# A change to a kernel

A Trainium2 kernel in raw Bass. Each change is traced through the code before it is run; then its result is given, and at the end why.

## The inputs

From the reference program:

~~~python
kernel_name = 'mk_decoder_postln_d2_seqx_r8_ce7ea5'
~~~

The reference program's inputs, by name, type and shape:

~~~text
x: float32 [4, 256, 256]
ctx_512: float32 [4, 256, 64]
L0_attn_Wqkv: float32 [768, 256]
L0_attn_bqkv: float32 [768]
L0_attn_Wout: float32 [256, 256]
L0_attn_bout: float32 [256]
L0_xattn_W_k: float32 [64, 64]
L0_xattn_b_k: float32 [64]
L0_xattn_ln_gamma: float32 [256]
L0_xattn_ln_beta: float32 [256]
L0_ffn_W_g: float32 [1024, 256]
L0_ffn_W_u: float32 [1024, 256]
L0_ffn_W_d: float32 [256, 1024]
L1_attn_wq: float32 [256, 2048]
L1_attn_bq: float32 [2048]
L1_attn_wkv: float32 [256, 1024]
L1_attn_bkv: float32 [1024]
L1_attn_wo: float32 [2048, 256]
L1_xattn_Wq: float32 [256, 256]
L1_xattn_Wkv_expand: float32 [512, 64]
L1_xattn_Wout: float32 [256, 256]
L1_ffn_gate_w: float32 [16, 256]
L1_ffn_expert_bias: float32 [16]
L1_ffn_w_gate: float32 [16, 128, 256]
L1_ffn_w_up: float32 [16, 128, 256]
L1_ffn_w_down: float32 [16, 256, 128]
L1_ffn_sw_gate: float32 [128, 256]
L1_ffn_sw_up: float32 [128, 256]
L1_ffn_sw_down: float32 [256, 128]
~~~

## The kernel

This version passes the check below. Parts that the changes do not touch are left out, as marked.

~~~python
from contextlib import ExitStack
import numpy as np
import concourse.bass as bass
from concourse import mybir
F32 = mybir.dt.float32
F32R = mybir.dt.float32r
BF16 = mybir.dt.bfloat16
U32 = mybir.dt.uint32
ACT = mybir.ActivationFunctionType
ALU = mybir.AluOpType
AX = mybir.AxisListType
P = 128
B, S, D = 4, 256, 256
TILES = B * S // P
C = D // P
NH, HD = 16, 16
# ... lines 17 to 19 left out
E, I, TOPK = 16, 128, 4
# ... lines 21 to 25 left out
UN = 12
UW = 12
N_P, N_PT = 4, 3
N_E = 4
T_LAG = 13
SH = T_LAG + 2
KQ, KT = 3 * HD, 3 * HD + 1
class Steps:
    def __init__(self, sem):
        self.sem = sem
# ... lines 36 to 50 left out
def build(nc, t, stop=6):
    ctx = ExitStack()
    with ctx:
        def sb(name, shape, dt=F32):
            return ctx.enter_context(nc.sbuf_tensor(name, shape, dt))
        def sem(name):
            return ctx.enter_context(nc.semaphore(name))
        X = sb("X", [P, TILES, D])
# ... lines 59 to 64 left out
        mv = sb("mv", [P, B, 2, 2])
        veps = sb("veps", [P, B, 2])
        rstd = sb("rstd", [P, B, 2])
        mhalf = sb("mhalf", [P, 8])
        wqkv = sb("wqkv", [P, C, 3 * D])
        wout = sb("wout", [P, C, D])
        bqk = sb("bqk", [P, 4])
        bqs = sb("bqs", [P, 2])
        bv = sb("bv", [P, D])
        bout = sb("bout", [P, D])
# ... lines 75 to 81 stand in the diff
        pbuf = sb("pbuf", [P, 2 * N_E, 512])
        prob, probT, pexp = pbuf[:, 0:N_P, :], pbuf[:, N_P:N_P + N_PT, :], pbuf[:, :, :].rearrange("p (n e) k -> p n e k", e=2)
        nmx = sb("nmx", [P, 2, 2, 4, 2])
        mT = sb("mT", [NH, 2, P], F32R)
        ones = sb("ones", [NH, P], F32R)
        ou = sb("ou", [P, 512])
        orv = sb("orv", [P, 16])
        aq = sb("aq", [P, 2, D])
        nmax = sb("nmax", [P, N_P, 4])
        rsum = sb("rsum", [P, N_P, 4])
# ... lines 92 to 132 left out
        top = sb("top", [P, TILES, 8])
        topi = sb("topi", [P, TILES, 8], U32)
        topf = sb("topf", [P, TILES, 8])
        iota = sb("iota", [P, E])
        csum = sb("csum", [P, TILES])
        cinv = sb("cinv", [P, TILES])
        cw = sb("cw", [P, TILES, E + 1])
        cwe = sb("cwe", [P, 2, TILES])
        with ExitStack() as early:
            def sb_early(name, shape, dt=F32):
                return early.enter_context(nc.sbuf_tensor(name, shape, dt))
# ... lines 144 to 148 left out
            vw = sb_early("vw", [P, TILES, DW])
            aw = sb_early("aw", [P, 2, QPG, S], F32R)
        XTr = sb("XTr", [P, 2, C, B * S], F32R)
        hid = sb("hid", [P, 4, 2, 512], F32R)
        wr = sb("wr", [P, 2, 2, 3 * D], F32R)
        sc_ = sb("sc_", [P, TILES, E])
        sel = sb("sel", [P, TILES, E])
        eq = sb("eq", [P, TILES, TOPK, E])
        pick = sb("pick", [P, TILES, E])
        cws = sb("cws", [P, TILES, E])
        stk_flat = stk[:, :, :, :, :].rearrange("p r a h s -> p (r a h s)")
        wo_parts_ = stk_flat[:, 0:2 * QPG * D].rearrange("p (a n) -> p a n", a=2)
# ... lines 161 to 167 stand in the diff
        def bank(name):
            return ctx.enter_context(nc.psum_tensor(name, [P, 512], F32))
        pSS, pTT = (ctx.enter_context(nc.psum_tensor(name, [P, 2, 512], F32)) for name in ("pS", "pTO"))
        pS = [pSS[:, 0, :], pSS[:, 1, :]]
        pT = pTT[:, 0, :]
        pO = [bank("pO0"), pTT[:, 1, :]]
        pG = [bank("pG0"), bank("pG1"), bank("pG2")]
        ld = {k: sem("loaded_" + k) for k in ("x0", "x", "k", "q", "v", "bqk", "bv", "a0", "x1", "ctx", "f", "w", "x2", "e",
                                              "wqk", "wv", "wo", "exp0", "exp1")}
        consts = sem("consts")
        ones_set = [sem(f"stack{r}_ones_set") for r in range(2)]
        vn_zeroed = sem("values_zeroed")
# ... lines 180 to 186 stand in the diff
        passed = {e: sem("passed_" + e) for e in ("dve", "pe", "pool", "sp")}
        score = Steps(sem("score_done"))
        maxed = Steps(sem("max_done"))
        exped = Steps(sem("exp_done"))
        recip = Steps(sem("recip_done"))
        normed = Steps(sem("norm_done"))
        transp = Steps(sem("transpose_done"))
        copied = Steps(sem("probT_done"))
        pved = Steps(sem("pv_done"))
        oread = Steps(sem("out_read"))
# ... lines 197 to 268 left out
        def stack(which, e, rows, b, pr, cols):
            return stk[64 * e:64 * e + rows, slot(b), 0 if which == "q" else 1, pr, cols]
# ... lines 271 to 276 left out
        def slot_uses(sub, b):
            return BATCHES_AT[sub] // 2 + b // 2
        def half_at(sub, b, half):
            return 2 * (BATCHES_AT[sub] + b) + half
        def by_head(ap, kind):
            return ap.rearrange("p (h k) -> p h k", h=4 if kind == "first" else 2)
        FIRST_STEP = -13
        WIDE_AT = 67 + SH
        WIDE_FROM = 83 + SH
        WIDE_READY = 89 + SH
        STEPS_END = {0: WIDE_FROM + 34 if stop > 3 else WIDE_READY, 4: (B - 1) * UN + 23 + SH}
        FRONT_STEPS = 24
# ... lines 289 to 294 stand in the diff
            return None
        def f_unit(o, at):
            return (o - at) // 2 if 0 <= o - at < 8 and (o - at) % 2 == 0 else None
        PASSES = [(0, 0), (1, 0), (0, 1)]
        W_PIECES = ([(ww[:, c * 512 + m * 256:c * 512 + m * 256 + 256], wq_parts[:, :, c, m * 256:m * 256 + 256])
                     for c in range(C) for m in range(2)]
                    + [(ww[:, 1024:1536].rearrange("p (c n) -> p c n", c=C)[:, :, 0:P], wk_parts)])
        WO_PIECES = [(ww[:, 1536 + D * h:1536 + D * (h + 1)], wo_parts_[:, :, D * h:D * (h + 1)]) for h in range(QPG)]
        SECOND_AT = {"first": WIDE_READY - WIDE_FROM, "middle": 0, "last": 0}
        DELAY = {"first": SECOND_AT["first"] - 1, "middle": 0, "last": 0}
# ... lines 305 to 341 left out
        block = ctx.enter_context(nc.Block())
        @block.tensor
        def _(pe):
# ... lines 345 to 365 left out
            def max_scores(sub, b, j):
                half, kind = S_KINDS[j]
                if j % 3 == 0:
                    pe.wait_ge(stacked[slot(b)][half], 64 * (slot_uses(sub, b) + 1))
# ... lines 370 to 383 left out
            def turned_scores(sub, b, j):
                half, kind = T_KINDS[j]
                if j % 3 == 0:
                    pe.wait_ge(m_land[slot(b)][half], 32 * (slot_uses(sub, b) + 1))
# ... lines 388 to 453 left out
            def project(sub, b, what):
# ... lines 455 to 458 left out
                if sub == 4 and b == 0:
                    pe.wait_ge(ld["x2"], 48)
                if sub == 0 and b == 0:
                    pe.wait_ge(ld[what], 16)
# ... lines 463 to 473 left out
            def project_values(sub, b):
                if sub == 0 and b == 0:
                    pe.wait_ge(ld["v"], 16)
# ... lines 477 to 486 left out
            def out_projection(sub, b, wo):
                if sub == 0 and b == 0:
                    pe.wait_ge(ld["a0"], 64)
# ... lines 490 to 496 left out
            def gated_softmax(b, o):
                bs = slice(b * S, (b + 1) * S)
                if o == 18:
                    if b == 0:
                        pe.wait_ge(ld["ctx"], 16)
# ... lines 502 to 508 left out
                if o == 20:
                    pe.wait_ge(x_done[0], b + 1)
                    transpose_batch(X[:, 2 * b:2 * b + 2, :], "x1T", b)
                if o == 22:
                    result(pe, "x1T", b)
                    result(pe, "kv", b)
                    bank, n = take("ctx", b)
# ... lines 516 to 518 left out
                if o == 24:
                    result(pe, "ctx", b)
# ... lines 521 to 525 left out
            def feed_forward(b, o):
# ... lines 527 to 529 left out
                for at, which in ((36, "gate"), (37, "up")):
                    k = f_unit(o, at)
                    if k is not None:
# ... lines 533 to 536 left out
                        bank, n = take(which, b, k)
                        for c in range(C):
                            a = pe.matmul(bank[:, :], qT[:, c, (k // 2) * P:(k // 2 + 1) * P],
                                          sgu[:, 0 if which == "gate" else 1, c, (k % 2) * 512:(k % 2 + 1) * 512],
# ... lines 541 to 559 left out
                    a.then_inc(gfull[n], 1)
            def gate_up(v, q):
                s, half = (q // 2) % 2, q % 2
                pe.wait_ge(e_silu.sem, e_silu.free(v, 2))
                pe.wait_ge(e_h.sem, e_h.free(v, 2))
                for u, bank in ((0, pS[half]), (1, (pT, pG[2])[half])):
                    for m, (pw, px) in enumerate(PASSES * C):
                        c = m // 3
                        o = u * D + c * P
                        a = pe.matmul(bank[:, :], wr[:, s, pw, o:o + P], XTr[:, px, c, half * 512:(half + 1) * 512],
# ... lines 570 to 579 stand in the diff
                    if o == -10:
# ... lines 581 to 586 stand in the diff
                        if o == 6 * half + 7:
                            turn_max(sub, b, half)
                        if o == T_LAG + 6 * half + 9:
                            turn_out(sub, b, half)
                    if o == SH + 15:
                        for half in range(2):
                            result(pe, "oT", sub, b, half)
                        pe.wait_ge(n_inv, 2 * half_at(sub, b, 1) + 2)
                        transpose_batch(aq, "aT", sub, b)
                    if o == SH + 17:
# ... lines 597 to 601 left out
                    if o == LAST_AT[sub] and stop > (3 if sub == 0 else 5):
                        pe.wait_ge(x_done[2 if sub == 0 else 4], b + 1)
                        transpose_batch(X[:, 2 * b:2 * b + 2, :], "last", sub, b)
# ... lines 605 to 610 left out
                if sub == 0 and stop > 3 and WIDE_AT <= s < WIDE_AT + QPG + 2:
                    n = s - WIDE_AT
                    if n == 0:
# ... lines 614 to 617 left out
                        pe.wait_ge(ld["wv"], 48)
                    bank, g = take("wide", n)
                    project_wide(bank, 0, n).then_inc(gfull[g], 1)
            def stream(sub, start):
                for s in range(start, STEPS_END[sub]):
                    at = pair(sub, s)
                    if at is not None:
                        if sub == 0 and s == 0:
                            pe.wait_ge(consts, 10)
                        if sub == 4 and s == 0:
                            pe.wait_ge(exped.sem, exped.done(G * UW - 1))
                        max_scores(sub, *at)
                    at = pair(sub, s - T_LAG)
                    if at is not None:
                        if sub == 4 and s == T_LAG:
                            pe.wait_ge(copied.sem, copied.done(G * UW - 1))
                            pe.wait_ge(oread.sem, oread.done(G * 8 - 1))
                        turned_scores(sub, *at)
                    at = pair(sub, s - T_LAG - 6)
                    if at is not None and at[1] % 3 == 0:
                        weighted_values(sub, at[0], at[1] // 3)
                    if sub == 0 and stop > 3 and s >= WIDE_FROM:
                        wide_step("first", 0, s - WIDE_FROM)
                    background(sub, s)
            def wide_step(phase, g, k):
                u0, o0 = g * UW, g * 8
                if k == 0:
                    for m in range(QPG + 2):
                        if phase == "first":
                            result(pe, "wide", m)
                        elif m >= QPG:
# ... lines 649 to 684 left out
                for what, m in wide_projection(phase, k):
# ... lines 686 to 691 left out
                    if m == QPG + 1:
                        pe.wait_ge(ld["wv"], g * 48 + (48 if what == "second" else 96))
                    bank, n = take_wide(what, m)
                    project_wide(bank, 1 if what == "second" else 0, m).then_inc(gfull[n], 1)
            def project_wide(bank, half, n):
                if n <= QPG:
                    for m, (pw, px) in enumerate(PASSES * C):
                        c = m // 3
                        w = wq_parts[:, pw, c, n * P:(n + 1) * P] if n < QPG else wk_parts[:, pw, c, :]
# ... lines 701 to 711 left out
            stream(0, FIRST_STEP)
            if stop > 3:
# ... lines 714 to 719 left out
                for k in range(WIDE_STEPS["last"]):
                    wide_step("last", G - 1, k)
                    if k >= FRONT_STEPS + FIRST_STEP and stop > 4:
                        background(4, k - FRONT_STEPS)
            if stop > 4:
                stream(4, WIDE_STEPS["last"] - FRONT_STEPS)
            if stop > 5:
                pe.wait_ge(ld["e"], 32)
# ... lines 728 to 756 left out
                            pe.wait_ge(down_parts, i * 4 + (q + 2))
                        down(i * 4 + q, q)
                pe.wait_ge(down_parts, 2 * E + 2)
                for q in range(2):
                    down(2 * E + q, q)
        @block.sync
        def _(sp):
            def load(dst, src, key):
                sp.dma_start(dst, src).then_inc(ld[key], 16)
            def store_stacks(sub, b):
# ... lines 767 to 775 stand in the diff
                             qr[:, b % 2, :, :, :].bitcast(F32).rearrange("p m x s -> p m (x s)")).then_inc(q_out[b % 2], 16)
            def ones_row(b):
                sp.wait_ge(consts, 8)
                for e in range(2):
                    sp.dma_start(stk[64 * e + KQ:64 * e + KT, slot(b), 1, :, :].bitcast(F32)
                                 .rearrange("p h (t k) -> p (h t) k", t=2), ones[:, :].bitcast(F32)).then_inc(ones_set[slot(b)], 16)
            def load_stacks(sub, b, half):
                n = BATCHES_AT[sub] + b
                if b >= 2:
                    sp.wait_ge(n_turn.sem, n_turn.done(pair_at(sub, b - 2, 3 * half + 2)))
                elif half == 0:
                    if sub == 4:
                        if b == 0:
                            sp.wait_ge(w_used, G)
                        else:
                            for batch in range(B):
                                wide_full(sp, "last", G - 1, "out", batch)
# ... lines 793 to 799 stand in the diff
                    src = qkd[n, w].rearrange("(pr e d) x s -> e (d x) pr s", e=2, d=HD)
                    for e in range(2):
                        sp.dma_start(stk[64 * e:64 * e + KQ, slot(b), w, prs, :].bitcast(F32),
                                     src[e, :, prs, :]).then_inc(stacked[slot(b)][half], 16)
            def load_max(sub, b, half):
                result(sp, "mT", sub, b, half)
                for e in range(2):
                    dst = stk[64 * e + KQ:64 * e + KT, slot(b), 0, 4 * half:4 * half + 4, :].bitcast(F32)
                    sp.dma_start(dst.rearrange("p a (t q) -> p (a t) q", t=2),
# ... lines 809 to 819 stand in the diff
            def load_group_qk(g):
                load(ww[:, 0:1024], t["wwide"][g, :, 0:1024].rearrange("o p n -> p (o n)"), "wqk")
                load(ww[:, 1024:1536].rearrange("p (c n) -> p c n", c=C)[:, :, 0:P],
                     t["wwide"][g, :, 1024:1536].rearrange("o p (c n) -> p (o c) n", c=C)[:, :, 0:P], "wqk")
            def load_group_v(g):
                load(ww[:, 1024:1536].rearrange("p (c n) -> p c n", c=C)[:, :, P:2 * P],
                     t["wwide"][g, :, 1024:1536].rearrange("o p (c n) -> p (o c) n", c=C)[:, :, P:2 * P], "wv")
                load(bw[:, :], t["bwide"][g, :, :].rearrange("o p n -> p (o n)"), "wv")
                load(bvw[:, :], t["bvwide"][g, :].rearrange("o n -> (o n)").partition_broadcast(P), "wv")
            def load_group_out(g):
                load(ww[:, 1536:2560], t["wwide"][g, :, 1536:2560].rearrange("o p n -> p (o n)"), "wo")
            x = t["x"].rearrange("(t p) d -> p t d", p=P)
            load(X[:, 0:2, :], x[:, 0:2, :], "x0")
            w = t["wqkvT"].rearrange("(c p) n -> p c n", p=P)
# ... lines 834 to 846 stand in the diff
            load(bk[:, :], t["bk"].rearrange("(l o) -> l o", o=1), "a0")
            load(bkb[:, :], t["bk"].partition_broadcast(P), "x1")
            load(gam[:, :], t["gamma"].partition_broadcast(P), "x1")
            load(bet[:, :], t["beta"].partition_broadcast(P), "x1")
            load(raw[:, 0, :, :], t["wgT"].rearrange("(c p) n -> p c n", p=P), "f")
# ... lines 852 to 858 stand in the diff
            load(xo[:, :, :], t["xoT"].rearrange("(c p) n -> p c n", p=P), "x2")
            load(gw[:, :, :], t["gateT"].rearrange("(c p) n -> p c n", p=P), "e")
            load(eb[:, :], t["ebias"].partition_broadcast(P), "e")
            load_group_qk(slice(0, 1))
            load_group_v(slice(0, 1))
            load_group_out(slice(0, 1))
            stream(0, 9, STEPS_END[0])
            if stop > 3:
                with sp.Fori(1, G) as g:
                    sp.wait_ge(w_lo, g * 5)
                    sp.sem_inc(passed["sp"], 1)
                    load_group_qk(bass.ds(g, 1))
                    sp.wait_ge(wo_lo, g * 4)
                    sp.sem_inc(passed["sp"], 1)
                    load_group_out(bass.ds(g, 1))
                    sp.wait_ge(w_used, g)
                    sp.wait_ge(w_bias, g * 2 + START)
                    sp.sem_inc(passed["sp"], 1)
                    load_group_v(bass.ds(g, 1))
            if stop > 5:
# ... lines 879 to 885 stand in the diff
                        sp.wait_ge(gu_parts, i * 4 + (2 * s - 2))
                        sp.wait_ge(down_parts, i * 4 + (2 * s - 2))
                        sp.sem_inc(passed["sp"], 1)
                        load(we[:, s, :], t["wexp"][bass.ds(i * 2 + s, 1), :, :].rearrange("o p n -> p (o n)"), f"exp{s}")
                sp.wait_ge(gu_parts, 2 * E - 2)
                sp.wait_ge(down_parts, 2 * E - 2)
                load(we[:, 0, :], t["wexp"][E, :, :], "exp0")
            out = t["out"].rearrange("(t p) d -> p t d", p=P)
            for tiles, batches in ((slice(0, 4), 2), (slice(4, 6), 3), (slice(6, 8), 4)):
                sp.wait_ge(x_done[stop - 1], batches)
                sp.dma_start(out[:, tiles, :], X[:, tiles, :]).then_inc(stored, 16)
            sp.wait_ge(stored, 48)
        @block.gpsimd
        def _(pool):
# ... lines 900 to 927 left out
            def low_piece(piece, n, high_done, low_done):
                x, dst = piece
                pool.wait_ge(high_done, n + 1)
                pool.tensor_tensor(dst[:, 1], x, dst[:, 0], ALU.subtract).then_inc(low_done, 1)
            def parts(x, dst, k, sem_):
                high, low = (dst[:, w] for w in range(2))
                pool.tensor_copy(high, x).then_inc(sem_, 1)
                pool.wait_ge(sem_, k + 1)
                pool.tensor_tensor(low, x, high, ALU.subtract).then_inc(sem_, 1)
            def low_activations(sub, b, xt):
                bs = slice(b * S, (b + 1) * S)
                low_piece((XT[:, :, bs], xt[:, :, :, bs]), b, xt_hi[sub], xt_lo[sub])
            def split(e, s, cols, done):
                pool.sem_inc(passed["pool"], 1)
                parts(we[:, s, cols], wr[:, s, :, cols], 2 * e, done)
            GU, DOWN = slice(0, 2 * D), slice(2 * D, 3 * D)
            def low_part(low, x, high, which, sub, b):
# ... lines 945 to 959 stand in the diff
                    if sub == 4 and o == 22 and stop > 5:
                        low_activations(4, b, XTr)
                    if sub == 0 and stop > 1:
                        if o == 26:
                            pool.wait_ge(x1_step, 9 * b + 3)
                            pool.tensor_tensor(xrs[:, :], xve[:, :], mhalf[:, 0:2], ALU.pow).then_inc(x1_rstd, 1)
                        if o == 29:
                            ln_root(1, b)
                    if sub == 0 and stop > 2:
                        if o == 31:
# ... lines 970 to 975 left out
                if sub == 4 and stop > 5 and s in (16, 22, 28, 34):
                    k = (s - 16) // 6
                    if k % 2 == 0:
                        pool.wait_ge(ld[f"exp{k // 2}"], 16)
                    split(k // 2, k // 2, *((GU, gu_parts), (DOWN, down_parts))[k % 2])
            def stream(sub, start):
                for s in range(start, STEPS_END[sub]):
                    background(sub, s)
                    if sub == 0 and stop > 3 and s >= WIDE_FROM:
                        wide_step("first", 0, s - WIDE_FROM)
# ... lines 986 to 994 left out
            stream(0, FIRST_STEP)
            if stop > 3:
# ... lines 997 to 999 left out
                for k in range(WIDE_STEPS["last"]):
                    wide_step("last", G - 1, k)
                    if k >= FRONT_STEPS + FIRST_STEP and stop > 4:
# ... lines 1003 to 1006 left out
            if stop > 4:
                stream(4, WIDE_STEPS["last"] - FRONT_STEPS)
            if stop > 5:
                def split_gu(e, s):
                    pool.wait_ge(ld[f"exp{s}"], e * 8 + (16 - 8 * s))
# ... lines 1012 to 1026 left out
        def _(act):
# ... lines 1028 to 1035 left out
            def exp_unit(u0, u, kind):
                act.wait_ge(maxed.sem, maxed.done(u0 + u))
                act.wait_ge(transp.sem, transp.free(u0 + u, N_P))
                src, dst = by_head(pS[u % 2], kind), by_head(prob[:, u % N_P, :], kind)
                for h in range(src.shape[1]):
                    e = act.activation(dst[:, h, :], src[:, h, :], ACT.Exp, bias=nmax[:, u % N_P, h:h + 1],
# ... lines 1042 to 1049 left out
            def copy_out(sub, b, half):
# ... lines 1051 to 1053 left out
                elif sub == 4 or b > 0:
                    full(act, "oT", *((sub, b - 1) if b > 0 else (0, B - 1)), 1)
                act.activation(ou[:, :], pO[0][:, :], ACT.Copy).then_inc(n_out.sem, 1)
            def copy_aT(sub, b):
                if b >= 2:
                    full(act, "out", sub, b - 2)
                elif sub == 4:
                    full(act, "out", 0, b + 2)
                bank, n = full(act, "aT", sub, b)
                act.activation(an[:, b % 2, :, :], bank[:, :].rearrange("p (c s) -> p c s", c=C),
                               ACT.Copy).then_inc(gread[n], 1)
            def queries_or_keys(sub, b, which):
# ... lines 1066 to 1081 stand in the diff
                            a = act.activation(dst[:, m, :], bank[:, m * S:(m + 1) * S], ACT.Identity, bias=bias, scale=scale)
                    else:
                        a = act.activation(dst[:, :, :], bank[:, :].rearrange("p (m s) -> p m s", m=2), ACT.Copy, scale=scale)
                a.then_inc(gread[g], 1)
            def copy_xT(b, *key):
                bank, n = full(act, *key)
                act.activation(XT[:, :, b * S:(b + 1) * S], bank[:, :].rearrange("p (c s) -> p c s", c=C),
                               ACT.Copy).then_inc(gread[n], 1)
            def gated_softmax(b, o):
                if o == 19:
                    if b == 0:
                        act.wait_ge(ld["a0"], 64)
# ... lines 1094 to 1097 left out
                if o == 23:
                    bank, n = full(act, "ctx", b)
# ... lines 1100 to 1126 left out
            def sign_weights(s):
                if s == 0:
                    act.wait_ge(ld["f"], 64)
                if s < 4:
                    act.activation(sgu[:, s // 2, s % 2, :], raw[:, s // 2, s % 2, :], ACT.Sign).then_inc(signs, 1)
                else:
                    part = slice(4 * (s - 4), 4 * (s - 3))
                    act.activation(wd[:, part, :], wd_raw[s - 4], ACT.Sign).then_inc(signs, 1)
            def silu_half(v, q):
                act.wait_ge(e_gu.sem, e_gu.done(v))
                act.wait_ge(e_h.sem, e_h.free(v, 2))
                act.activation(sg[:, q % 2, :], pS[q % 2], ACT.Silu).then_inc(e_silu.sem, 1)
            def hidden_high(v, q):
                act.wait_ge(e_h.sem, e_h.done(v))
# ... lines 1141 to 1151 stand in the diff
                    if o == SH + 16:
                        copy_aT(sub, b)
                    if sub == 0 and stop > 1:
                        gated_softmax(b, o - SH)
                    if sub == 0 and stop > 2:
                        feed_forward(b, o - SH)
                    if o == LAST_AT[sub] + 1 and stop > (3 if sub == 0 else 5):
                        copy_xT(b, "last", sub, b)
                    if o == LAST_AT[sub] + 2 and stop > (3 if sub == 0 else 5):
                        if sub == 0 and b == 0:
                            act.wait_ge(n_turn.sem, n_turn.done(B * PAIRS - 1))
                        result(act, "last", sub, b)
                        bs = slice(b * S, (b + 1) * S)
                        act.activation((xt_wide if sub == 0 else XTr)[:, 0, :, bs], XT[:, :, bs],
                                       ACT.Copy).then_inc(xt_hi[sub], 1)
                if sub == 4 and stop > 5 and s == 55 + SH:
                    silu_half(0, 0)
                if sub == 4 and stop > 5 and s == 57 + SH:
                    hidden_high(0, 0)
                if sub == 0 and stop > 2 and 12 <= s < 18:
                    sign_weights(s - 12)
# ... lines 1173 to 1181 stand in the diff
                    bias_tables(0)
            def stream(sub, start):
                for s in range(start, STEPS_END[sub]):
                    at = pair(sub, s - T_LAG)
                    if at is not None:
                        if sub == 4 and s == T_LAG:
                            act.wait_ge(transp.sem, transp.done(G * UW - 1))
                            act.wait_ge(pved.sem, pved.done(G * UW - 1))
                        exp_turned(sub, *at)
                    background(sub, s)
                    if sub == 0 and stop > 3 and s >= WIDE_FROM:
                        wide_step("first", 0, s - WIDE_FROM)
            def bias_tables(g):
                act.wait_ge(ld["wv"], g * 48 + 48)
# ... lines 1196 to 1203 left out
            def high_piece(piece, done):
                x, dst = piece
                act.activation(dst[:, 0], x, ACT.Copy).then_inc(done, 1)
            def wide_step(phase, g, k):
                u0 = g * UW
                if 1 <= k < 5:
                    if k == 1:
                        act.wait_ge(ld["wo"], g * 16 + 16)
# ... lines 1212 to 1217 left out
                if 0 <= p < 5 and phase != "last":
                    if p == 0:
                        act.wait_ge(ld["wqk"], g * 32 + 64)
# ... lines 1221 to 1240 left out
            act.wait_ge(ld["bqk"], 16)
            act.activation(bqs[:, :], bqk[:, 0:2], ACT.Copy, scale=HD ** -0.5).then_inc(bias_q, 1)
            act.wait_ge(bias_q, 1)
            stream(0, FIRST_STEP)
            if stop > 3:
# ... lines 1246 to 1250 left out
                for k in range(WIDE_STEPS["last"]):
                    if k >= FRONT_STEPS + FIRST_STEP and stop > 4:
                        background(4, k - FRONT_STEPS)
                    wide_step("last", G - 1, k)
            if stop > 4:
                stream(4, WIDE_STEPS["last"] - FRONT_STEPS)
# ... lines 1257 to 1268 left out
        def _(dve):
# ... lines 1270 to 1276 left out
            def max_narrow(sub, b, j):
# ... lines 1278 to 1281 left out
                dst = nmx[:, half, :, :, 0] if kind == "first" else nmx[:, half, :, 2 * kind:2 * kind + 2, 1]
                dve.reduce_max(dst, pSS[:, :, :].rearrange("p e (h k) -> p e h k", h=4 if kind == "first" else 2), AX.X,
                               negate=True).then_inc(n_max.sem, 1)
            def copy_max(sub, b, half):
                if BATCHES_AT[sub] + b > 0:
                    before = (sub, b - 1) if b > 0 else (0, B - 1)
                    dve.wait_ge(m_land[slot(before[1])][half], 32 * (slot_uses(*before) + 1))
                bank, n = full(dve, "mT", sub, b, half)
                dve.tensor_copy(mT[:, half, :], bank[0:NH, 0:P]).then_inc(gread[n], 1)
            def divide_out(sub, b, half):
# ... lines 1292 to 1303 left out
                for q in range(2):
                    dst = aq[:, q, half * P:(half + 1) * P].rearrange("p (c e d) -> p e c d", e=2, d=HD)
                    a = dve.tensor_tensor(dst, v[:, :, q, :, 0:HD],
# ... lines 1307 to 1310 left out
            def max_unit(u0, u, kind):
                dve.wait_ge(score.sem, score.done(u0 + u))
                v = by_head(pS[u % 2], kind)
                dve.reduce_max(nmax[:, u % N_P, 0:v.shape[1]], v, AX.X, negate=True).then_inc(maxed.sem, 1)
# ... lines 1315 to 1323 left out
            def ln_stats(sub, b):
# ... lines 1325 to 1329 left out
                for q in range(2):
                    a = dve.bn_stats(stat[:, b, q, :], X[:, 2 * b + q, :])
# ... lines 1332 to 1338 left out
            def ln_apply(sub, b):
                dve.wait_ge(ln_rstd[sub], b + 1)
                for q in range(2):
                    a = dve.tensor_scalar(X[:, 2 * b + q, :], X[:, 2 * b + q, :], mv[:, b, q, 0:1], rstd[:, b, q:q + 1],
                                          ALU.subtract, ALU.mult)
                a.then_inc(x_done[sub], 1)
            def add_out(sub, b):
                if sub == 0 and b == 0:
                    dve.wait_ge(ld["a0"], 64)
                    dve.wait_ge(ld["x1"], 48)
                bank, n = full(dve, "out", sub, b)
                xb = X[:, 2 * b:2 * b + 2, :]
                dve.tensor_tensor(xb, bank[:, :].rearrange("p (t d) -> p t d", t=2), xb, ALU.add).then_inc(gread[n], 1)
                result(dve, "out", sub, b)
                if sub == 0:
                    dve.tensor_tensor(xb, xb, bout[:, :].unsqueeze(1).broadcast_to([P, 2, D]),
# ... lines 1355 to 1360 left out
            def values(sub, b):
                if b >= 2:
                    dve.wait_ge(n_pv.sem, n_pv.done(half_at(sub, b - 1, 0) - 1))
                elif sub == 4:
                    dve.wait_ge(n_pv.sem, n_pv.done(2 * B - 1))
                dve.wait_ge(vn_zeroed, 2)
                if sub == 0 and b == 0:
                    dve.wait_ge(ld["bv"], 16)
                bank, n = full(dve, "v", sub, b)
                src = bank[:, :].rearrange("p (t h d) -> p t h d", t=2, d=HD)
                for q in range(2):
                    dst = vn[:, b % 2, q, :, 0:HD]
                    if sub == 0:
                        a = dve.tensor_tensor(dst, src[:, q], bv[:, :].rearrange("p (h d) -> p h d", d=HD), ALU.add)
                    else:
                        a = dve.tensor_copy(dst, src[:, q])
                a.then_inc(gread[n], 1)
            def gated_softmax(b, o):
                at = 9 * b
                if o == 19:
                    if b > 0:
                        full(dve, "ctx", b - 1)
# ... lines 1383 to 1400 left out
                if o == 27:
# ... lines 1402 to 1413 left out
                    dve.reduce_max(xnm[:, :], z[:, :, :], AX.X, negate=True).then_inc(x1_step, 1)
                if o == 29:
# ... lines 1416 to 1418 left out
                    for q in range(2):
                        a = dve.scalar_tensor_tensor(X[:, 2 * b + q, :], z[:, q, :], xri[:, q:q + 1],
                                                     X[:, 2 * b + q, :], ALU.mult, ALU.add)
# ... lines 1422 to 1426 left out
            def feed_forward(b, o):
                at = 11 * b
                if o == 31:
# ... lines 1430 to 1432 left out
                    for q in range(2):
                        a = dve.bn_stats(fst[:, q, :], X[:, 2 * b + q, :])
# ... lines 1435 to 1441 left out
                if o == 32:
                    dve.wait_ge(f_rstd, b + 1)
                    for q in range(2):
                        a = dve.tensor_scalar(xn[:, q, :], X[:, 2 * b + q, :], fmv[:, q, 0:1], frs[:, q:q + 1],
# ... lines 1446 to 1448 left out
                    dve.reduce_max(amax[:, :], xn[:, :, :], AX.X, apply_absolute_value=True).then_inc(f_step, 1)
# ... lines 1450 to 1483 left out
                if o in (44, 48):
                    q = (o - 44) // 4
                    bank, n = full(dve, "down", b, q)
                    dve.tensor_tensor(X[:, 2 * b + q, :], bank[:, 0:D], X[:, 2 * b + q, :], ALU.add).then_inc(gread[n], 1)
# ... lines 1488 to 1490 left out
                        ln_stats(2, b)
                if o == 49:
                    ln_apply(2, b)
            def hidden(v, q):
                dve.wait_ge(e_silu.sem, e_silu.done(v))
                dve.wait_ge(e_hi.sem, e_hi.free(v, 2))
                dve.wait_ge(e_lo.sem, e_lo.free(v, 2))
                dve.tensor_tensor(pr[:, q % 2, :], (pT, pG[2][:, :])[q % 2], sg[:, q % 2, :], ALU.mult).then_inc(e_h.sem, 1)
            def hidden_low(v, q):
                dve.wait_ge(e_h.sem, e_h.done(v))
# ... lines 1501 to 1507 stand in the diff
                    if sub == 4 and o == -12:
# ... lines 1509 to 1514 stand in the diff
                        if o == 6 * half + 8:
                            copy_max(sub, b, half)
                        if o == T_LAG + 6 * half + 10:
                            divide_out(sub, b, half)
                    o -= SH
                    if o == 18:
                        add_out(sub, b)
                    if o == 19:
                        ln_apply(sub, b)
                    if sub == 0 and stop > 1:
# ... lines 1525 to 1538 left out
            def stream(sub, start):
                for s in range(start, STEPS_END[sub]):
                    at = pair(sub, s)
                    if at is not None:
                        max_narrow(sub, *at)
                    background(sub, s)
                    if sub == 0 and stop > 3 and s >= WIDE_FROM:
                        wide_step("first", 0, s - WIDE_FROM)
            def wide_step(phase, g, k):
# ... lines 1548 to 1589 left out
                if b is not None:
# ... lines 1591 to 1593 left out
                    xb = X[:, 2 * b:2 * b + 2, :]
                    dve.tensor_tensor(xb, bank[:, :].rearrange("p (t d) -> p t d", t=2), xb, ALU.add).then_inc(gread[n], 1)
# ... lines 1596 to 1606 left out
            stream(0, FIRST_STEP)
            if stop > 3:
# ... lines 1609 to 1613 left out
                for k in range(WIDE_STEPS["last"]):
                    if k >= FRONT_STEPS + FIRST_STEP and stop > 4:
# ... lines 1616 to 1622 left out
            if stop > 4:
                stream(4, WIDE_STEPS["last"] - FRONT_STEPS)
            if stop > 5:
                dve.wait_ge(ld["e"], 32)
                for n in (0, 1):
                    g_result(dve, base[5][n], n)
                wide = [P, TILES, E]
                dve.tensor_tensor(sel[:, :, :], sc_[:, :, :], eb[:, :].unsqueeze(1).broadcast_to(wide), ALU.add).then_inc(e_step, 1)
                dve.wait_ge(e_step, 1)
                for q in range(TILES):
# ... lines 1633 to 1635 left out
                for q in range(TILES):
# ... lines 1637 to 1647 left out
                dve.tensor_reduce(pick[:, :, :], eq[:, :, :, :].rearrange("p t k e -> p t e k"), AX.X, ALU.add).then_inc(e_step, 1)
# ... lines 1649 to 1651 left out
                dve.tensor_reduce(csum[:, :], cws[:, :, :], AX.X, ALU.add).then_inc(e_step, 1)
# ... lines 1653 to 1658 left out
                def combine(v, q):
                    for n in range(2):
                        bank = g_wait(dve, down_k(v, n), n)
                        dve.wait_ge(gread[n], down_k(v, n))
                        for w in range(2):
                            tile = 4 * (q % 2) + 2 * n + w
                            a = dve.scalar_tensor_tensor(X[:, tile, :], bank[:, w * D:(w + 1) * D],
                                                         cwe[:, (q // 2) % 2, tile:tile + 1], X[:, tile, :],
# ... lines 1667 to 1701 left out
def layouts(a):
# ... lines 1703 to 1712 left out
    out = {
# ... lines 1714 to 1716 left out
        "bqk": a["L0_attn_bqkv"][:2 * D].reshape(4, P).T,
        "bv": a["L0_attn_bqkv"][2 * D:],
# ... lines 1719 to 1750 left out
~~~

## The check

Each version is built for the chip and then run in the instruction-level simulator with its race detector on. The run must end, and the outputs must be finite and agree with the reference within bounds. A version can fail by a data race, a semaphore race, a deadlock, NaN or inf, wrong values, a read of memory that it has not written, or a refusal by the build. The simulator fills memory that was never written with NaN and refuses most reads of bytes that still belong to an earlier tile.

## Change 1, to the kernel above

~~~diff
--- before.py
+++ after.py
@@ -75,7 +75,7 @@
         qf = sb("qf", [P, C, S])
         kf = sb("kf", [P, C, S])
         qr = sb("qr", [P, 2, C, 2, S], F32R)
-        kr = sb("kr", [P, C, 2, S], F32R)
+        kr = sb("kr", [P, 2, C, 2, S], F32R)
         stk = sb("stk", [P, 2, 2, 8, S], F32R)
         vn = sb("vn", [P, 2, 2, NH, 32])
         an = sb("an", [P, 2, C, S])
@@ -161,7 +161,7 @@
         aw_low = stk_flat[:, 2 * QPG * D:4 * QPG * D].rearrange("p (b h s) -> p b h s", b=2, h=QPG)
         xt_wide = stk_flat[:, 4 * QPG * D:].rearrange("p (a c n) -> p a c n", a=2, c=C)
         wq_parts = qr[:, :, :, :, :].rearrange("p b c a s -> p (b c a s)").rearrange("p (a c n) -> p a c n", a=2, c=C)
-        wk_parts = kr[:, :, :, 0:P].rearrange("p c a n -> p a c n")
+        wk_parts = kr[:, 0, :, :, 0:P].rearrange("p c a n -> p a c n")
         wd_raw = (kw[:, :].rearrange("p (w d) -> p w d", d=D), vw[:, :, :].rearrange("p t (h d) -> p (t h d)", h=1)
                   .rearrange("p (w d) -> p w d", d=D))
         raw = qw[:, :, :].rearrange("p (u c) n -> p u c n", u=2)
@@ -180,7 +180,7 @@
         gfull = [sem(f"general{n}_full") for n in range(3)]
         gread = [sem(f"general{n}_read") for n in range(3)]
         qk_low = sem("qk_low")
-        k_out = sem("keys_in_dram")
+        k_out = [sem(f"keys{w}_in_dram") for w in range(2)]
         q_out = [sem(f"queries{w}_in_dram") for w in range(2)]
         stacked = [[sem(f"stack{r}{half}_landed") for half in range(2)] for r in range(2)]
         m_land = [[sem(f"max{r}{half}_landed") for half in range(2)] for r in range(2)]
@@ -289,6 +289,8 @@
         LAST_AT = {0: 50 + SH, 4: 20 + SH}
         def tasks(sub, s):
             return [(b, s - UN * b) for b in range(B)]
+        def early(s):
+            return [(b, s - 3 * b) for b in range(B)]
         def pair(sub, s):
             if 0 <= s < B * UN and s % 2 == 0:
                 return s // UN, s % UN // 2
@@ -570,10 +572,10 @@
                                       start=m == 0, stop=m == 3 * C - 1)
                 a.then_inc(e_gu.sem, 1)
             def background(sub, s):
-                for b, o in tasks(sub, s):
+                for b, o in early(s):
                     if o == -11:
                         if sub == 0:
-                            pe.wait_ge(ld["x" if b else "x0"], 16)
+                            pe.wait_ge(ld["x" if b else "x0"], 16 * max(b, 1))
                         else:
                             pe.wait_ge(x_done[3], b + 1)
                         transpose_batch(X[:, 2 * b:2 * b + 2, :], "xT", sub, b)
@@ -581,6 +583,7 @@
                         project(sub, b, "k")
                     if o == -9:
                         project(sub, b, "q")
+                for b, o in tasks(sub, s):
                     if o == 5:
                         project_values(sub, b)
                     for half in range(2):
@@ -767,9 +770,9 @@
                 n = BATCHES_AT[sub] + b
                 keys, queries = (qkd[n, w].rearrange("(m p) x s -> p m x s", p=P) for w in (1, 0))
                 sp.wait_ge(qk_low, 2 * n + 1)
-                sp.dma_start(keys[:, :, 0], kr[:, :, 0].bitcast(F32)).then_inc(k_out, 16)
+                sp.dma_start(keys[:, :, 0], kr[:, b % 2, :, 0].bitcast(F32)).then_inc(k_out[b % 2], 16)
                 sp.dma_start(keys[:, :, 1:3].rearrange("p m x s -> p m (x s)"),
-                             kr[:, :, :, :].bitcast(F32).rearrange("p m x s -> p m (x s)")).then_inc(k_out, 16)
+                             kr[:, b % 2, :, :, :].bitcast(F32).rearrange("p m x s -> p m (x s)")).then_inc(k_out[b % 2], 16)
                 sp.wait_ge(qk_low, 2 * n + 2)
                 sp.dma_start(queries[:, :, 2], qr[:, b % 2, :, 0].bitcast(F32)).then_inc(q_out[b % 2], 16)
                 sp.dma_start(queries[:, :, 0:2].rearrange("p m x s -> p m (x s)"),
@@ -793,7 +796,7 @@
                         ones_row(b)
                     sp.wait_ge(ones_set[slot(b)], BATCHES_AT[sub] // B * 32 + 32)
                 if half == 0:
-                    sp.wait_ge(k_out, 32 * n + 32)
+                    sp.wait_ge(k_out[b % 2], 32 * slot_uses(sub, b) + 32)
                     sp.wait_ge(q_out[b % 2], 32 * slot_uses(sub, b) + 32)
                 prs = slice(4 * half, 4 * half + 4)
                 for w in (1, 0):
@@ -809,11 +812,15 @@
                                  mT[8 * e:8 * e + 8, half, :].bitcast(F32)).then_inc(m_land[slot(b)][half], 16)
             def stream(sub, start, end):
                 for s in range(start, end):
-                    for b, o in tasks(sub, s):
+                    for b, o in early(s):
                         if o == -6:
                             store_stacks(sub, b)
+                        if o == -5 and b < 2:
+                            load_stacks(sub, b, 0)
+                            load_stacks(sub, b, 1)
+                    for b, o in tasks(sub, s):
                         for half in range(2):
-                            if o == 6 * half - 5:
+                            if o == 6 * half - 5 and b >= 2:
                                 load_stacks(sub, b, half)
                             if o == 6 * half + 8:
                                 load_max(sub, b, half)
@@ -834,13 +841,15 @@
             load(wqkv[:, :, D:2 * D], w[:, :, D:2 * D], "k")
             load(bqk[:, :], t["bqk"], "bqk")
             load(wqkv[:, :, 0:D], w[:, :, 0:D], "q")
+            for b in range(1, B):
+                load(X[:, 2 * b:2 * b + 2, :], x[:, 2 * b:2 * b + 2, :], "x")
+            for b in range(2):
+                ones_row(b)
+            stream(0, -6, -1)
             load(wqkv[:, :, 2 * D:3 * D], w[:, :, 2 * D:3 * D], "v")
             load(bv[:, :], t["bv"].partition_broadcast(P), "bv")
-            load(X[:, 2:TILES, :], x[:, 2:TILES, :], "x")
             load(cx[:, :], t["ctxT"], "ctx")
-            for b in range(2):
-                ones_row(b)
-            stream(0, -6, 0)
+            stream(0, -1, 4)
             load(bout[:, :], t["bout"].partition_broadcast(P), "a0")
             load(wout[:, :, :], t["woutT"].rearrange("(c p) n -> p c n", p=P), "a0")
             load(wk[:, :], t["wkT"], "a0")
@@ -852,7 +861,7 @@
             load(raw[:, 1, :, :], t["wuT"].rearrange("(c p) n -> p c n", p=P), "f")
             for part in range(2):
                 load(wd_raw[part], t["wdT"].rearrange("(c p) n -> p c n", p=P)[:, 4 * part:4 * part + 4, :], "f")
-            stream(0, 0, 9)
+            stream(0, 4, 9)
             load(pes[:, :, :], t["pe"], "w")
             load(xq[:, :, :], t["xqT"].rearrange("(c p) n -> p c n", p=P), "x2")
             load(xkv[:, :], t["xkvT"], "x2")
@@ -879,7 +888,7 @@
                 for s in range(2):
                     load(we[:, s, :], t["wexp"][s, :, :], f"exp{s}")
             if stop > 4:
-                stream(4, -6, STEPS_END[4])
+                stream(4, FIRST_STEP, STEPS_END[4])
             if stop > 5:
                 with sp.Fori(1, E // 2) as i:
                     for s in range(2):
@@ -945,15 +954,16 @@
                 result(pool, which, sub, b)
                 pool.tensor_tensor(low, x[:, :, :], high, ALU.subtract).then_inc(qk_low, 1)
             def background(sub, s):
-                for b, o in tasks(sub, s):
+                for b, o in early(s):
                     if sub == 4 and o == -13:
                         ln_root(3, b)
+                    if o == -8:
+                        low_part(kr[:, b % 2, :, 1], kf, kr[:, b % 2, :, 0], "k", sub, b)
+                    if o == -7:
+                        low_part(qr[:, b % 2, :, 1], qf, qr[:, b % 2, :, 0], "q", sub, b)
+                for b, o in tasks(sub, s):
                     if sub == 0 and o == 52 + SH and stop > 3:
                         low_activations(0, b, xt_wide)
-                    if o == -8:
-                        low_part(kr[:, :, 1], kf, kr[:, :, 0], "k", sub, b)
-                    if o == -7:
-                        low_part(qr[:, b % 2, :, 1], qf, qr[:, b % 2, :, 0], "q", sub, b)
                     o -= SH
                     if o == 18:
                         ln_root(sub, b)
@@ -1066,16 +1076,13 @@
                 n = BATCHES_AT[sub] + b
                 if sub == 4 and b < 2:
                     act.wait_ge(w_used, G)
-                if which == "q":
-                    if slot_uses(sub, b) > 0:
-                        act.wait_ge(q_out[b % 2], 32 * slot_uses(sub, b))
-                elif n > 0:
-                    act.wait_ge(k_out, 32 * n)
+                if slot_uses(sub, b) > 0:
+                    act.wait_ge((q_out if which == "q" else k_out)[b % 2], 32 * slot_uses(sub, b))
                 if n > 0:
                     act.wait_ge(qk_low, 2 * n - (1 if which == "k" else 0))
                 bank, g = full(act, which, sub, b)
                 scale = HD ** -0.5 if which == "q" else 1.0
-                for dst in (qf, qr[:, b % 2, :, 0]) if which == "q" else (kf, kr[:, :, 0]):
+                for dst in (qf, qr[:, b % 2, :, 0]) if which == "q" else (kf, kr[:, b % 2, :, 0]):
                     if sub == 0:
                         for m in range(2):
                             bias = bqs[:, m:m + 1] if which == "q" else bqk[:, 2 + m:3 + m]
@@ -1141,11 +1148,12 @@
                 act.wait_ge(gfull[1], down_k(v - 4) + 1)
                 act.activation(hid[:, q % 4, 0, :], pr[:, q % 2, :], ACT.Copy).then_inc(e_hi.sem, 1)
             def background(sub, s):
-                for b, o in tasks(sub, s):
+                for b, o in early(s):
                     if o == -9:
                         queries_or_keys(sub, b, "k")
                     if o == -8:
                         queries_or_keys(sub, b, "q")
+                for b, o in tasks(sub, s):
                     for half in range(2):
                         if o == T_LAG + 6 * half + 8:
                             copy_out(sub, b, half)
@@ -1173,9 +1181,9 @@
                 if sub == 0 and stop > 3 and 53 <= s < 58:
                     if s == 53:
                         act.wait_ge(ld["wqk"], 32)
-                        act.wait_ge(k_out, 32 * B)
                         for w in range(2):
                             act.wait_ge(q_out[w], 32 * (B // 2))
+                            act.wait_ge(k_out[w], 32 * (B // 2))
                     high_piece(W_PIECES[s - 53], w_hi)
                 if sub == 0 and stop > 3 and s == 60:
                     act.wait_ge(ld["w"], 16)
@@ -1501,7 +1509,7 @@
                 dve.wait_ge(e_hi.sem, e_hi.done(v))
                 dve.tensor_tensor(hid[:, q % 4, 1, :], pr[:, q % 2, :], hid[:, q % 4, 0, :], ALU.subtract).then_inc(e_lo.sem, 1)
             def background(sub, s):
-                for b, o in tasks(sub, s):
+                for b, o in early(s):
                     if sub == 4 and o == -13:
                         wide_read(dve, "last", G - 1, "out", b)
                         ln_stats(3, b)
@@ -1509,6 +1517,7 @@
                         ln_apply(3, b)
                     if o == -10:
                         copy_xT(b, "xT", sub, b)
+                for b, o in tasks(sub, s):
                     if o == 6:
                         values(sub, b)
                     for half in range(2):
~~~

### Trace

1. The diff in order:
   - `kr` grows to `[P, 2, C, 2, S]` (+4096 bytes per partition); `wk_parts` views `kr[:, 0]`.
   - `k_out` becomes two semaphores indexed by `b % 2`.
   - `early(s)` pairs batch b with `s - 3 * b`; `tasks` keeps 12.
   - PE: transpose, k and q projection move to `early`; the `ld["x"]` wait becomes `16 * max(b, 1)`.
   - SP: `store_stacks` uses kr by parity; `load_stacks` waits on `k_out[b % 2]`; stores, and loads of b < 2, move to `early`; `ones_row` moves up; X loads split into three DMAs on `ld["x"]`; stream ranges are cut again; `stream(4, ...)` begins at FIRST_STEP.
   - Pool: the early root and low parts move. ACT: projection copies move, with waits by parity, and the wide guard changes. DVE: stats, apply and `copy_xT` move.

2. Does the new `kr` layout keep every view valid? `kr[:, b % 2, :, 0]` is `[P, C, S]`, as `kf`. The store takes `kr[:, b % 2, :, :, :]` as `p m x s`, as before. `wk_parts` yields `[P, C, 2, P]` permuted to a, c order, 128 columns each, in slot 0. Before the wide weights overwrite it, ACT waits for `k_out[w] >= 64` for both w. Each parity gets two batches of 32, so 64 means all key stores have landed. The views and this guard hold. The growth is 4 KiB; the complete space total cannot be formed from the printed lines.

3. Can a `k_out` wait be met by the wrong store? For sub 0, b = 0 and b = 1 use different semaphores. For b = 2 ACT waits `k_out[0] >= 32 * 1` before writing kr slot 0. The b = 2 store waits `qk_low >= 2*2+1 = 5`, which Pool reaches only after ACT produced that key. Thus the second pair of increments on `k_out[0]` follows a wait that saw the first 32. Load b = 2 waits 64. For sub 4, b = 0, uses = 2, the wait is 64 and all four earlier DMAs are counted. Within a pair the thresholds count both DMAs. Closed.

4. Are the single buffers `qf` and `kf` safe at spacing three? ACT for key n waits `qk_low >= 2n - 1`; n = 1 gives 1, the first key low part. Query n waits 2n; n = 1 gives 2, the first query low part. At n = 3 the values are 5 and 6. Pool issues k, q, k, q at s = -8, -7, -5, -4, so the counts name those instructions. Closed.

5. Does SP visit each early task once? Stores fall at s = -6, -3, 0, 3 for b = 0 to 3. `stream(0, -6, -1)` covers the first two and loads at -5 and -2. `stream(0, -1, 4)` covers 0 and 3. Loads of b = 2 and b = 3 remain in `tasks`: half 0 at s = 19 and 31, half 1 at s = 25 and 37, all in the later stream. No store is lost. `ones_row(0)` and `ones_row(1)` stand before the first load of stacks, and wait for `consts`, whose setters are not printed in full but were required before as well.

6. Now the X loads. SP issues
   `for b in range(1, B): load(X[:, 2 * b:2 * b + 2, :], x[:, 2 * b:2 * b + 2, :], "x")`
   and `load` is `sp.dma_start(dst, src).then_inc(ld[key], 16)`. There is no wait between the three transfers. They write tiles 2-3, 4-5 and 6-7, 2048 bytes per partition each, and all add to the same `ld["x"]`.

7. PE reads them with `pe.wait_ge(ld["x" if b else "x0"], 16 * max(b, 1))`: b = 0 waits 16 on `x0`; b = 1 waits 16, b = 2 waits 32, b = 3 waits 48 on `x`. Does 16 identify the DMA for tiles 2-3? The Trainium skill's DMA page states that completion is not FIFO per issuing engine, and that each of up to 16 SDMA engines posts its own +1. It gives this very hazard: two in-flight DMAs sharing one semaphore let a wait for a multiple of 16 pass on the later one's increments. With a 128-partition tile, k = 16, so a count of 16 may be eleven from the first DMA and five from the second. Even with an indivisible increment, the second DMA could supply the 16.

8. Does something else order the three? Between the SP issues nothing waits. PE at s = -8 (b = 1) goes straight from this wait to `transpose_batch(X[:, 2:4, :], ...)`. Other preceding PE waits in the printed lines concern `ld["k"]`, `ld["q"]` and batch 0; SP issues these weight loads before the three X loads, so their completion says nothing about the three. The b = 2 wait of 32 at s = -5 has the same fault, with the b = 3 DMA still in flight. Only b = 3, waiting 48, counts all increments. The old code had one DMA on `x` and waited for its full 16, so the property was there and is now gone.

9. Do comparable shared semaphores show such partial waits? `a0` is waited at 64 for its four loads (bout, wout, wk, bk), `x1` at 48 for three, `f` at 64 for four, `x2` at 48 for three, and `wv` at 48 per group, with later groups issued after waits. Those thresholds require all outstanding increments. `ld["x"]` is the one that does not.

10. Sub 4: batches start at s = -13, -10, -7, -4, within the last wide phase. PE waits `x_done[3] >= b + 1`, and DVE `wide_read(..., "out", b)` needs the wide output of batch b. Whether that output is issued in time lies in lines left out of `wide_step`, so a hang there can be neither shown nor excluded. It would come long after step 7's place in the run.

11. Weighing: the parity semaphores, the half buffers and the SP ranges close. The partial waits on `ld["x"]` are present on every schedule and are reached with the second batch, near the start. The affected data are also read without a firm order, but the primary defect is a wait that different increments can meet. The forecast is a semaphore race on `ld["x"]`.

Verdict before the run: it fails with a semaphore race (chance of passing: 6 in 100).

### Result

The version failed with a semaphore race.

~~~text
SemaphoreRace: PE (I-90) waits for semaphore $101 loaded_x >= 16, which can be met by SP (I-3693) (incremented it to 16) and also by SP (I-3695) (incremented it to 48): on hardware the wait may pass after either.
~~~

## Trying a fix

Step 7 found this fault. `loaded_x` is `ld["x"]`; the PE wait for 16 (I-90) is batch 1's. The SP increments to 16 (I-3693) and 48 (I-3695) fit the first and third transfers of step 6. Each of the three transfers needs its own semaphore.

~~~diff
--- before.py
+++ after.py
@@ -173,5 +173,5 @@
         pO = [bank("pO0"), pTT[:, 1, :]]
         pG = [bank("pG0"), bank("pG1"), bank("pG2")]
-        ld = {k: sem("loaded_" + k) for k in ("x0", "x", "k", "q", "v", "bqk", "bv", "a0", "x1", "ctx", "f", "w", "x2", "e",
+        ld = {k: sem("loaded_" + k) for k in ("x0", "x", "xb2", "xb3", "k", "q", "v", "bqk", "bv", "a0", "x1", "ctx", "f", "w", "x2", "e",
                                               "wqk", "wv", "wo", "exp0", "exp1")}
         consts = sem("consts")
@@ -576,5 +576,5 @@
                     if o == -11:
                         if sub == 0:
-                            pe.wait_ge(ld["x" if b else "x0"], 16 * max(b, 1))
+                            pe.wait_ge(ld[("x0", "x", "xb2", "xb3")[b]], 16)
                         else:
                             pe.wait_ge(x_done[3], b + 1)
@@ -843,5 +843,5 @@
             load(wqkv[:, :, 0:D], w[:, :, 0:D], "q")
             for b in range(1, B):
-                load(X[:, 2 * b:2 * b + 2, :], x[:, 2 * b:2 * b + 2, :], "x")
+                load(X[:, 2 * b:2 * b + 2, :], x[:, 2 * b:2 * b + 2, :], ("x", "xb2", "xb3")[b - 1])
             for b in range(2):
                 ones_row(b)
~~~

Each X transfer now has one semaphore, whose only increment is 16, and PE waits for that full count before it transposes the matching tiles. The early order and the split loads remain. The patch adds two semaphores and no memory; the full semaphore count is not printed. The main risk is a fault hidden behind this one, most likely where the early steps of sub 4 meet the last wide phase in left-out lines. Chance of passing: 73 in 100.

The patched version passed the check.

The run confirms that the patched version passes the check; it was not run on a chip. The patch cures the fault, since each of the waits for `b` = 1, 2 and 3 now counts one transfer alone. It gives up two semaphores and no overlap or part of the change. No message named the old wait for 32, so the part for `b` = 2 is not proven alone. The try says that each transfer needs its own semaphore, which is too strict: a wait for 48 at `b` = 1 would also serve, but would hold PE for all three loads.

## Why change 1 failed

The rule comes from the message and agrees with the skill's DMA page: a wait must not be satisfiable by different increments, so two DMAs in flight must not share one semaphore unless the wait counts both in full. Before the change one DMA filled X from tile 2 on, and its full count was the threshold.

A chip can be harmed: the DMA page reports stale partitions on trn2 when two transfers in flight share a semaphore. `transpose_batch` would then read X before its load lands. This kernel on a chip: not run.

The trace in hindsight. Steps 6 and 7 decided it, with step 8 excluding another order. Rechecked and holding: 2048 bytes per pair of tiles, PE at s = -8 and -5, key stores at s = -6, -3, 0 and 3, and 64 for each parity of `k_out` in sub 0. Step 3's sub 4 count and step 10 rested partly on left-out lines. The patched version keeps the parity buffers, the `early` order and `stream(4, FIRST_STEP, ...)`, so step 10's doubt about a hang and the untotalled space of step 2 are settled for this check.

To carry over. When one DMA is split into several in flight together, check that each consumer either waits for the full sum of a shared semaphore or has a semaphore for its own piece. A partial threshold does not name the piece that landed.
